# A change to a kernel

A Trainium2 kernel in raw Bass. Each change is traced through the code before it is run; then its result is given, and at the end why.

## The inputs

From the reference program:

~~~python
kernel_name = 'mk_seq_preln_d1_jaxref_r8_92be91'
_drawn_inputs = setup_inputs
def setup_inputs(seed: int=0):
    np.random.seed(seed)
    _w = jnp.asarray
    def _L0_attn_setup():
        import jax, jax.numpy as jnp
        import numpy as np
        B, L, D = (2, 256, 256)
        H, HK = (32, 8)
        HD = D // H
        W = 128
        key = jax.random.key(seed)
        ks = jax.random.split(key, 5)
        s = 1.0 / np.sqrt(D).astype(np.float32)
        return {'x': jax.random.normal(ks[0], (B, L, D), jnp.float32), 'wq': jax.random.normal(ks[1], (D, D), jnp.float32) * s, 'wk': jax.random.normal(ks[2], (D, HK * HD), jnp.float32) * s, 'wv': jax.random.normal(ks[3], (D, HK * HD), jnp.float32) * s, 'wo': jax.random.normal(ks[4], (D, D), jnp.float32) * s}
    _L0_attn_in = _L0_attn_setup()
    def _L0_ffn_setup():
        import jax, jax.numpy as jnp
        import numpy as np
        E, TOPK, H, I, NSH = (8, 2, 256, 640, 2)
        B, S = (2, 128)
        key = jax.random.key(seed)
        ks = jax.random.split(key, 8)
        sc = 0.02
        return {'x': jax.random.normal(ks[0], (B, S, H), dtype=jnp.float32), 'w_router': jax.random.normal(ks[1], (E, H), dtype=jnp.float32), 'wg': jax.random.normal(ks[2], (E, I, H), dtype=jnp.float32) * sc, 'wu': jax.random.normal(ks[3], (E, I, H), dtype=jnp.float32) * sc, 'wd': jax.random.normal(ks[4], (E, H, I), dtype=jnp.float32) * sc, 'sg': jax.random.normal(ks[5], (NSH, I, H), dtype=jnp.float32) * sc, 'su': jax.random.normal(ks[6], (NSH, I, H), dtype=jnp.float32) * sc, 'sd': jax.random.normal(ks[7], (NSH, H, I), dtype=jnp.float32) * sc}
    _L0_ffn_in = _L0_ffn_setup()
    _d = {'L0_attn_x': _L0_attn_in['x'], 'L0_attn_wq': _L0_attn_in['wq'], 'L0_attn_wk': _L0_attn_in['wk'], 'L0_attn_wv': _L0_attn_in['wv'], 'L0_attn_wo': _L0_attn_in['wo'], 'L0_ffn_w_router': _L0_ffn_in['w_router'], 'L0_ffn_wg': _L0_ffn_in['wg'], 'L0_ffn_wu': _L0_ffn_in['wu'], 'L0_ffn_wd': _L0_ffn_in['wd'], 'L0_ffn_sg': _L0_ffn_in['sg'], 'L0_ffn_su': _L0_ffn_in['su'], 'L0_ffn_sd': _L0_ffn_in['sd']}
    _x0 = _d['L0_attn_x']
    _d['L0_attn_x'] = jax.random.normal(jax.random.fold_in(jax.random.key(seed), 1), (2, 1024, 256), dtype=_x0.dtype)
    del _x0
    return _d
def setup_inputs(seed=0):
    import zlib
    import numpy as np
    out = dict(_drawn_inputs(seed))
    spreads = {}
    factors = {'L0_ffn_w_router': 3.41, 'L0_ffn_wg': 2.991, 'L0_ffn_wu': 2.963, 'L0_ffn_wd': 2.961}
    for name, (base, spread) in spreads.items():
        noise = np.random.default_rng([zlib.crc32(name.encode()), seed]).standard_normal(out[name].shape)
        drawn = base * np.exp(spread * noise) if base else spread * noise
        out[name] = jnp.asarray(drawn.astype(out[name].dtype))
    for name, factor in factors.items():
        out[name] = (out[name] * factor).astype(out[name].dtype)
    return out
~~~

## The kernel

This version passes the check below. Parts that the changes do not touch are left out, as marked.

~~~python
from contextlib import ExitStack
import numpy as np
import concourse.bass as bass
from concourse import mybir
P = 128
B, L, D = 2, 1024, 256
T = B * L
NT = T // P
H, KV, HD = 32, 8, 8
REP = H // KV
BAND = 128
E, TOPK, I, NSH = 8, 2, 640, 2
KD = D // P
KI = I // P
NC = 4
CT = T // NC
TPC = CT // P
NG = B * KV
# ... lines 19 to 21 left out
SCALE = 1.0 / float(np.sqrt(np.float32(HD)))
BOUNDED = 40.0
ROUNDING = 1.02
PARTS = 3
ROWS = PARTS * PARTS * HD
SHIFT_ROWS = 2
# ... lines 28 to 34 stand in the diff
BLOCKS, BW = KD + 1, 2 * I
assert KI * D == BW
WSLOTS = 4
PRODUCTS = ((0, 0), (0, 1), (1, 0))
# ... lines 39 to 41 left out
F32 = mybir.dt.float32
F32R = mybir.dt.float32r
BF16 = mybir.dt.bfloat16
I32 = mybir.dt.int32
# ... lines 46 to 77 stand in the diff
    shift_scr = nc.dram_tensor("shift_scr", [NG, SHIFT_ROWS, REP * KT, P], BF16).ap()
    w_scr = nc.dram_tensor("w_scr", [E * BLOCKS, P, 2, BW], F32).ap()
    o_scr = nc.dram_tensor("o_scr", [QC, NG, REP, 2 * HD, CT], F32).ap()
    xn_scr = nc.dram_tensor("xn_scr", [T + P, D], F32).ap()
    ctx = ExitStack()
    with ctx:
        def sb(name, shape, dt=F32):
            return ctx.enter_context(nc.sbuf_tensor(name, shape, dt))[tuple(slice(None) for _ in shape)]
        def sem(name):
            return ctx.enter_context(nc.semaphore(name))
        xres = sb("xres", [P, NT, D])
# ... lines 89 to 107 left out
        tile_ef = sb("tile_ef", [P, NTILE])
        tile_slot = sb("tile_slot", [P, NTILE], I32)
        tile_need = sb("tile_need", [P, NTILE], I32)
        tile_after = sb("tile_after", [P, NTILE], I32)
        tile_first = sb("tile_first", [P, NTILE])
        adds_before = sb("adds_before", [P, NTILE])
        last_pairs = sb("last_pairs", [P, 1], I32)
        tile_end = sb("tile_end", [P, E], I32)
        steps = sb("steps", [P, NTILE])
        tile_starts = sb("tile_starts", [P, NTILE + 1])
        prio = sb("prio", [P, NT, E])
# ... lines 119 to 124 stand in the diff
        fence = sb("fence", [P, 2 * WSLOT + ARENA])
        start = nc.sbuf_base - 4 * (2 * WSLOT + ARENA)
        def at(name, shape, dt, word):
            return nc.alloc_sbuf_tensor_at(name, shape, dt, offset=start + 4 * word)[tuple(slice(None) for _ in shape)]
        wr_all = at("wr_all", [P, WSLOTS, BLOCKS, 2, BW], F32R, 0)
        arena = at("arena", [P, ARENA], F32, 2 * WSLOT)
        X2, HSH = 2 * WSLOT, 2 * WSLOT + 2 * KD * T
        HR = 3
        x2T = at("x2T", [P, 2, KD, T], F32R, 2 * WSLOT + X2)
        hsh = at("hsh", [P, HR, 2, CT], F32R, 2 * WSLOT + HSH)
        w_staged = wr_all[:, 1, 1:3]
        parts = at("parts", [P, 2, 3, PARTS, CT], BF16, 0)
        top = [0]
        def carve(n):
            a = arena[:, top[0]:top[0] + n]
# ... lines 140 to 146 stand in the diff
        x1T = carve(2 * KD * CT).rearrange("p (s k t) -> p s k t", s=2, k=KD)
        rem = carve(2 * 3 * CT).rearrange("p (s m t) -> p s m t", s=2, m=3)
        assert top[0] <= ring_end
        top[0] = 0
        gqst = carve(REP * L // 2).bitcast(BF16).rearrange("p (h q) -> p h q", h=REP)
        gkst = carve(L // 2).bitcast(BF16)
        top[0] = WSLOT
        xnc = carve(TPC * D).rearrange("p (t d) -> p t d", d=D)
# ... lines 155 to 179 left out
        raw = at("raw", [P, 2, BW], F32, 2 * WSLOT + top[0])
# ... lines 181 to 184 left out
        vst = carve(2 * KT * 32).rearrange("p (s t c) -> p s t c", s=2, t=KT)
        qst = carve(2 * REP // 2 * L // 2).bitcast(BF16).rearrange("p (s h q) -> p s h q", s=2, h=REP // 2)
        kst = carve(2 * L // 2).bitcast(BF16).rearrange("p (s k) -> p s k", s=2)
# ... lines 188 to 200 left out
        osb = carve(QC * 512).rearrange("p (s q) -> p s q", s=QC)
# ... lines 202 to 209 left out
        ps = ctx.enter_context(nc.psum_tensor("ps", [P, 8, 512], F32))[:, :, :]
        w_in, const = sem("w_in"), sem("const")
        dve_step, pool_step = sem("dve_step"), sem("pool_step")
        a_xn, a_tp, a_xT, a_proj, a_v, a_vsb = (sem(n) for n in ("a_xn", "a_tp", "a_xT", "a_proj", "a_v", "a_vsb"))
        a_p0, a_rem, a_p1, a_p2 = (sem(n) for n in ("a_p0", "a_rem", "a_p1", "a_p2"))
        qk_stored = [sem("qk_stored0"), sem("qk_stored1")]
        shift_stored = sem("shift_stored")
        m_in, m_scores, m_free, m_t, m_shift = (sem(n) for n in ("m_in", "m_scores", "m_free", "m_t", "m_shift"))
# ... lines 218 to 224 stand in the diff
        r_exp, r_sel, r_rank, r_hot, r_table, r_tiles, r_index = (sem(n) for n in (
            "r_exp", "r_sel", "r_rank", "r_hot", "r_table", "r_tiles", "r_index"))
        w_raw, w_stored = [sem("w_raw0"), sem("w_raw1")], [sem("w_stored0"), sem("w_stored1")]
        w_hi, w_split, w_ready = sem("w_hi"), sem("w_split"), sem("w_ready")
        w_loaded = [sem(f"w_loaded{n}") for n in range(WSLOTS)]
        c_xlo, s_hi, s_split, e_xlo, e_hThi, r_pos, r_pos_hot, r_place = (sem(n) for n in (
            "c_xlo", "s_hi", "s_split", "e_xlo", "e_hThi", "r_pos", "r_pos_hot", "r_place"))
        s_gu, s_act, s_hid, s_down, s_out = (sem(n) for n in ("s_gu", "s_act", "s_hid", "s_down", "s_out"))
        e_in = [sem("e_in0"), sem("e_in1")]
        e_tx, e_xT, e_gu, e_act, e_hid, e_th, e_hT, e_mm, e_y = (sem(n) for n in (
            "e_tx", "e_xT", "e_gu", "e_act", "e_hid", "e_th", "e_hT", "e_mm", "e_y"))
        row_out = [sem(f"row_out{c}") for c in range(NC)]
        e_added = [sem("e_added0"), sem("e_added1")]
        y_free, now_ix = sem("y_free"), sem("now_ix")
        apart = sem("apart")
        ln_var, ln_sd = sem("ln_var"), sem("ln_sd")
        first_const, zero_ready, ident_ready = sem("first_const"), sem("zero_ready"), sem("ident_ready")
        x_in = [sem(f"x_in{c}") for c in range(NC)]
        a_sq, a_norm, u_norm, u_top, u_root, u_row, u_bias, u_flag = (sem(n) for n in (
            "a_sq", "a_norm", "u_norm", "u_top", "u_root", "u_row", "u_bias", "u_flag"))
        u_shift, u_step, a_normax = sem("u_shift"), sem("u_step"), sem("a_normax")
        band_ready = sem("band_ready")
# ... lines 247 to 249 left out
        A_DVE = A_LN
        C_DVE = 4 + TPC + 2 * TPC + 1 + TPC - 1
        QK_STORE = 16 * 3
        STACK_IN = 16 * 2 * PARTS
        PAIR_IN = 2 * (STACK_IN + 16)
        block = ctx.enter_context(nc.Block())
        def wait_apart(eng, what, value):
            eng.wait_ge(what, value)
            eng.sem_inc(apart, 1)
        def layernorm(eng, src, dst, base, n0, xn_done, round_):
            n = n0
            for t in range(TPC):
                nc.vector.bn_stats(stats[:, t, :], src(t)).then_inc(dve_step, 1)
                n += 1
            for t in range(TPC):
                wait_apart(eng, dve_step, base + n0 + t + 1)
                nc.vector.bn_aggr(meanvar[:, t, :], stats[:, t, :]).then_inc(dve_step, 1)
                n += 1
            eng.wait_ge(dve_step, base + n)
# ... lines 269 to 272 left out
            eng.wait_ge(dve_step, base + n)
# ... lines 274 to 291 left out
        def _(sp):
            for one in (*qk_stored, m_scores, shift_stored, *o_stored, c_proj, c_kept, m_shift, s_hid, s_out, e_xT,
                        e_hid, e_hT, e_y, e_xlo, e_mm, *w_stored, a_vsb, a_normax, c_lsb):
                sp.sem_inc(one, FIRST)
            sp.sem_inc(w_split, 2)
# ... lines 297 to 312 left out
            def load_stack(n, s):
                for half in range(2):
                    x0, r0 = half * (REP // 2 * L), half * HALF
                    for r, m in enumerate(PARTNERS):
                        sp.dma_start(qst[r0:r0 + m * HD, s, :, :],
                                     q_scr[0:m, ds(n, 1), :, x0:x0 + REP // 2 * L].rearrange("a o d x -> (o d) a x")) \
                            .then_inc(st_in[s], 16)
                        sp.dma_start(kst[r0:r0 + m * HD, s, :],
                                     k_scr[r, ds(n * HD, HD), :].unsqueeze(1).to_broadcast([HD, m, L])) \
                            .then_inc(st_in[s], 16)
                        r0 += m * HD
            for c in range(NC):
                b, qc = divmod(c, QC)
                for m in range(3):
                    sp.wait_ge(a_p2, c * 3 + m + 1)
                    r0, r = (b * (H * HD) + m * P, P) if m < 2 else (b * (KV * HD), KV * HD)
                    rows = (q_rows if m < 2 else k_scr)[:, r0:r0 + r, qc * CT:(qc + 1) * CT]
                    sp.dma_start(rows.rearrange("a r t -> r a t"), parts[0:r, qc, m, :, :]).then_inc(qk_stored[qc], 16)
# ... lines 331 to 337 left out
            def load_shift(n, s):
                for half in range(2):
                    r0, n0 = half * HALF + PAIR_ROWS, half * (REP // 2 * KT)
                    sp.dma_start(qst[r0:r0 + SHIFT_ROWS, s, :, :],
                                 shift_scr[ds(n, 1), :, n0:n0 + REP // 2 * KT, :]
                                 .rearrange("o a (h t) q -> (o a) h (t q)", h=REP // 2)).then_inc(st_in[s], 16)
            sp.wait_ge(u_flag, 1)
            with sp.If(sp.value_load(flag[0:1, 0:1], min_val=0, max_val=1) > 0):
                for qc in range(QC):
                    sp.wait_ge(qk_stored[qc], B * QK_STORE + FIRST)
                with sp.Fori(0, NG) as n:
                    sp.wait_ge(m_scores, n * (REP * KT) + FIRST)
# ... lines 350 to 353 left out
                sp.wait_ge(shift_stored, 32 + 16 * NG + FIRST)
                sp.wait_ge(m_scores, NG * REP * KT + FIRST)
# ... lines 356 to 367 left out
            def store_acc(n, qc):
                sp.wait_ge(acc_free, n * QC + (2 + qc + 1))
                for h in range(REP):
                    sp.dma_start(o_scr[qc, ds(n, 1), h, :, :].rearrange("o r t -> (o r) t"),
                                 osb[32 * h:32 * h + 2 * HD, qc, :]).then_inc(o_stored[qc], 16)
            def load_raw(n, blocks, first):
                for p in range(2):
                    sp.wait_ge(w_split, n * 2 + (p + 1))
                    sp.dma_start(raw[:, p, :], blocks[ds(n * 2 + (p - first), 1)].rearrange("o p n -> (o p) n")) \
                        .then_inc(w_raw[p], 16)
            def store_split(n):
                for p in range(2):
                    sp.wait_ge(w_split, n * 2 + (p + 3))
# ... lines 381 to 406 stand in the diff
                    for part, dst in ((0, numer), (1, denom)):
                        n0 = b * KV + k * (KV // 2)
                        sp.dma_start(dst[:, k, :], o_scr[qc, n0:n0 + KV // 2, :, part * HD:(part + 1) * HD, :]
# ... lines 410 to 416 stand in the diff
                sp.wait_ge(c_proj, c * 2 + FIRST)
                load_sums(c)
            sp.wait_ge(p_free, (NG + 1) * UNITS)
            for qc in range(QC):
                sp.wait_ge(o_stored[qc], 16 * REP * NG + FIRST)
            for p in range(2):
                sp.wait_ge(w_stored[p], 16 * SPLIT_PAIRS + FIRST)
            def load_expert(e):
                n = slot_of(e)
                for k in range(BLOCKS):
                    sp.dma_start(wr_all[:, n, k].rearrange("p w n -> p (w n)").bitcast(F32),
                                 w_scr[e * BLOCKS + k].rearrange("p w n -> p (w n)")).then_inc(w_loaded[n], 16)
                    sp.wait_ge(w_loaded[n], 16 * (e // WSLOTS * BLOCKS + k + 1))
                sp.sem_inc(w_ready, 1)
            load_expert(0)
            def store_rows(c):
                sp.wait_ge(s_out, c * TPC + TPC + FIRST)
                sp.dma_start(out[c * CT:(c + 1) * CT, :].rearrange("(t p) d -> p t d", p=P),
                             xres[:, c * TPC:(c + 1) * TPC, :]).then_inc(row_out[c], 16)
# ... lines 436 to 455 left out
        def _(pool):
            n = [0]
            def step(ins):
                n[0] += 1
                ins.then_inc(pool_step, 1)
                pool.wait_ge(pool_step, n[0])
            step(nc.gpsimd.memset(ident[:, :], 0.0))
            nc.gpsimd.affine_select(out=ident[:, :], in_=ident[:, :], compare_op=ALU.not_equal, fill=1.0, base=0,
                                    pattern=[[-1, P]], channel_multiplier=1).then_inc(ident_ready, 1)
# ... lines 465 to 469 left out
            for w, rows in enumerate((REP * HD, HD)):
                step(nc.gpsimd.affine_select(out=headsum[:, w, :], in_=headsum[:, w, :], compare_op=ALU.is_ge, fill=0.0,
                                             base=0, pattern=[[-rows, 32]], channel_multiplier=1))
                nc.gpsimd.affine_select(out=headsum[:, w, :], in_=headsum[:, w, :], compare_op=ALU.is_ge, fill=0.0,
                                        base=rows - 1, pattern=[[rows, 32]], channel_multiplier=-1) \
# ... lines 475 to 477 left out
            nc.gpsimd.memset(qst[:, :, :, :].bitcast(F32), 0.0).then_inc(const, 1)
            nc.gpsimd.memset(kst[:, :, :], 1.0).then_inc(const, 1)
            nc.gpsimd.memset(ones_row[:, :], 1.0).then_inc(const, 1)
            step(nc.gpsimd.memset(before[:, :], 1.0))
            nc.gpsimd.affine_select(out=before[:, :], in_=before[:, :], compare_op=ALU.is_gt, fill=0.0, base=0,
                                    pattern=[[1, P]], channel_multiplier=-1).then_inc(const, 1)
# ... lines 484 to 487 left out
            nc.gpsimd.iota(adds_before[:, :].rearrange("p (i a) -> p i a", a=2), [[16, NTILE // 2], [16, 2]], base=0,
                           channel_multiplier=0, allow_small_or_imprecise_dtypes=True).then_inc(const, 1)
# ... lines 490 to 495 left out
            nc.gpsimd.iota(tile_starts[:, :], [[P, NTILE + 1]], base=0, channel_multiplier=0,
# ... lines 497 to 499 left out
            nc.gpsimd.iota(prio[:, :, :], [[0, NT], [-1, E]], base=E, channel_multiplier=0,
                           allow_small_or_imprecise_dtypes=True).then_inc(const, 1)
            wide = (2 * KT - 1) * P
            step(nc.gpsimd.memset(bandmask[:, :], MASKED))
            step(nc.gpsimd.affine_select(out=bandmask[:, :], in_=bandmask[:, :], compare_op=ALU.is_gt, fill=0.0,
                                         base=(KT - 1) * P, pattern=[[-1, wide]], channel_multiplier=1))
# ... lines 506 to 521 stand in the diff
            def gather(j, p, n):
                need = pool.value_load(tile_need[0:1, ds(j, 1)], min_val=1, max_val=E)
                wait_apart(pool, w_ready, need)
                stage(now_from[:, p:p + 1], slot_from[:, ds(j, 1)], n)
# ... lines 526 to 528 left out
            def add(j, i, p, n):
                pool.wait_ge(e_y, j + 1 + FIRST)
                stage(now_to[:, p:p + 1], slot_to[:, ds(j, 1)], n)
                after = pool.value_load(tile_after[0:1, ds(j, 1)], min_val=16, max_val=16 * (NTILE // 2 + 1))
                wait_apart(pool, e_added[1 - p], after)
# ... lines 534 to 538 left out
                pool.sem_inc(y_free, 1)
# ... lines 540 to 554 left out
                    gather(j + 4, p, i * 4 + (p * 2 + 5))
                    add(j, i, p, i * 4 + (p * 2 + 6))
            pairs = for_pairs(pool, 2, pair_rows)
            for j in range(4):
# ... lines 559 to 565 stand in the diff
            def xT1_out(c):
                act.wait_ge(a_tp, c + 1)
                for k in range(KD):
                    nc.scalar.copy(x1T[:, c % 2, k, :], ps[:, k, :]).then_inc(a_xT, 1)
            def first_parts(c):
                qc = c % QC
                act.wait_ge(qk_stored[qc], c // QC * QK_STORE + FIRST)
                for m in range(3):
                    r = P if m < 2 else KV * HD
                    act.wait_ge(a_proj, c * 3 + m + 1)
                    nc.scalar.copy(parts[0:r, qc, m, 0, :], ps[0:r, 2 + m, :]).then_inc(a_p0, 1)
                    act.wait_ge(a_p0, c * 3 + m + 1)
                    nc.scalar.activation(squares[0:r, qc, m, :], parts[0:r, qc, m, 0, :], ACT.Square).then_inc(a_sq, 1)
                    act.wait_ge(a_rem, c * 3 + m + 1)
                    nc.scalar.copy(parts[0:r, qc, m, 1, :], rem[0:r, qc, m, :]).then_inc(a_p1, 1)
            for dst, w in ((wq_sb, wq), (wk_sb, wk), (wv_sb, wv), (wo_sb, wo), (wr_sb, wr)):
                act.dma_start(dst, w.rearrange("(k p) n -> p k n", p=P)).then_inc(w_in, 16)
# ... lines 583 to 588 left out
                    xT1_out(c + 1)
                if c + 2 < NC:
                    root(c + 3)
            act.wait_ge(u_top, 1)
# ... lines 593 to 605 stand in the diff
                    nc.scalar.copy(x2T[:, 0, k, ds(c * CT, CT)], ps[:, 6 + k, :]).then_inc(c_xT, 1)
                act.dma_start(xn_scr[ds(c * CT, CT), :].rearrange("(t p) d -> p t d", p=P), xnc).then_inc(c_kept, 16)
            STEPS = NSH * KI
            def shared(c, more):
# ... lines 610 to 624 left out
            nc.scalar.activation(rt[:, 0, :, :], logits[:, :, :], ACT.Exp, scale=-1.0).then_inc(r_exp, 1)
# ... lines 626 to 640 left out
            def pair(i):
                for p in range(2):
                    j = i * 2 + p
                    hT_out(j, p)
                    gate(j + 1, 1 - p)
                    xT_out(j + 2, p)
# ... lines 647 to 652 left out
        def _(dve):
            dve.sem_inc(m_free, 2)
            dve.sem_inc(a_p1, 3)
            dve.sem_inc(acc_free, 2)
            dve.sem_inc(y_free, 1)
# ... lines 658 to 661 left out
            def last_parts(c):
                b, qc = divmod(c, QC)
                for m in range(3):
                    r = P if m < 2 else KV * HD
                    dve.wait_ge(a_p0, c * 3 + m + 1)
                    nc.vector.tensor_tensor(rem[0:r, qc, m, :], ps[0:r, 2 + m, :], parts[0:r, qc, m, 0, :],
                                            ALU.subtract).then_inc(a_rem, 1)
                    dve.wait_ge(a_p1, c * 3 + (m + 1 + 3))
                    nc.vector.tensor_tensor(parts[0:r, qc, m, 2, :], rem[0:r, qc, m, :], parts[0:r, qc, m, 1, :],
                                            ALU.subtract).then_inc(a_p2, 1)
# ... lines 672 to 704 left out
            nc.vector.tensor_copy(shift_fill, ps[:, 7, 128:129].to_broadcast([P, 512])).then_inc(u_bias, 1)
            base = NC * A_DVE
            dve.wait_ge(u_flag, 2)
            with dve.If(dve.value_load(flag[0:1, 0:1], min_val=0, max_val=1) > 0):
                dve.wait_ge(band_ready, 1)
                with dve.Fori(0, NG) as g:
                    for q in range(REP * KT):
                        wait_apart(dve, m_scores, g * (REP * KT) + (q + 1) + FIRST)
                        w0 = (KT - 1 - q % KT) * P
                        nc.vector.tensor_tensor_reduce(
                            out=maxjunk[:, q % 2, :], in0=ps[:, 2 * (q % 2):2 * (q % 2) + 2, :].rearrange("p b n -> p (b n)"),
                            in1=bandmask[:, w0:w0 + L], scale=1.0, scalar=-3.0e38, op0=ALU.add, op1=ALU.max,
# ... lines 717 to 719 left out
                    nc.vector.tensor_scalar(shift[0:REP * KT, 0, :], ps[0:REP * KT, 7, 0:P], -1.0, None, ALU.mult) \
                        .then_inc(m_step, 1)
                    dve.wait_ge(m_step, g + 1)
                    nc.vector.scalar_tensor_tensor(out=shift[0:REP * KT, 1, :], in0=ps[0:REP * KT, 7, 0:P], scalar=-1.0,
                                                   in1=shift[0:REP * KT, 0, :], op0=ALU.mult, op1=ALU.subtract) \
                        .then_inc(m_shift, 1)
# ... lines 726 to 759 stand in the diff
            INVERT = 4
            def invert(c, i):
                if i == 0:
                    dve.wait_ge(c_in, c * 64 + 64)
                n = CT // INVERT
                nc.vector.reciprocal(denom[:, :, i * n:(i + 1) * n], denom[:, :, i * n:(i + 1) * n]).then_inc(dve_step, 1)
            def normalize(c):
                dve.wait_ge(dve_step, c * C_DVE + (first_base + INVERT))
# ... lines 768 to 780 left out
            def xT_copy(c):
# ... lines 782 to 785 left out
                nc.vector.tensor_tensor(x2T[:, 1, :, ds(c * CT, CT)], xTc, x2T[:, 0, :, ds(c * CT, CT)].bitcast(F32),
                                        ALU.subtract).then_inc(c_xlo, 1)
# ... lines 788 to 793 left out
            def shared(c, more, routing=()):
                if more:
                    invert(c + 1, 0)
                for q in range(STEPS):
# ... lines 798 to 801 left out
                    nc.vector.tensor_tensor(hsh[:, q % HR, 1, :], hsf[:, q % 2, :], hsh[:, q % HR, 0, :].bitcast(F32),
                                            ALU.subtract).then_inc(s_split, 1)
# ... lines 804 to 807 left out
                    if more and q == 4:
                        new_rows(c + 1)
                    if more and q == 7:
                        xT_copy(c + 1)
                    if more and q == 9:
                        logits_out(c + 1)
                    if not more and q < len(routing):
                        routing[q]()
                dve.wait_ge(s_down, c + 1)
# ... lines 817 to 826 stand in the diff
            with dve.Fori(0, NC - 1) as c:
                shared(c, True)
            base += NC * C_DVE
            count = [base]
# ... lines 831 to 834 left out
            score, eq, first, second, s2, sel, pre = (rt[:, i] for i in range(1, 8))
# ... lines 836 to 873 left out
            def count_tiles():
# ... lines 875 to 880 left out
                pair = [end0, end1]
# ... lines 882 to 889 left out
            def place():
# ... lines 891 to 961 left out
            def xT_low(j, p):
                dve.wait_ge(e_xT, j + 1 + FIRST)
                nc.vector.tensor_tensor(xsT[:, p, 1], ps[:, 7, 0:D].rearrange("p (k t) -> p k t", k=KD),
                                        xsT[:, p, 0].bitcast(F32), ALU.subtract).then_inc(e_xlo, 1)
# ... lines 966 to 992 left out
        def _(pe):
# ... lines 994 to 1036 left out
            with pe.If(pe.value_load(flag[0:1, 0:1], min_val=0, max_val=1) > 0):
                with pe.Fori(0, NG) as n:
                    pe.wait_ge(m_in, n * STACK_IN + STACK_IN)
                    for h in range(REP):
                        for qt in range(KT):
                            q = h * KT + qt
                            pe.wait_ge(m_free, n * (REP * KT) + (q + 1))
                            for half in range(2):
                                last = nc.tensor.matmul(ps[:, 2 * (q % 2) + half, :], gqst[0:ROWS, h, qt * P:(qt + 1) * P],
                                                        gkst[0:ROWS, half * 512:(half + 1) * 512], start=True, stop=True)
                            last.then_inc(m_scores, 1)
                    pe.wait_ge(m_free, n * (REP * KT) + (REP * KT + 2))
# ... lines 1049 to 1098 stand in the diff
                pe.wait_ge(c_lsb, c + FIRST)
                for t in range(TPC):
                    for k in range(KD):
                        last = nc.tensor.matmul(ps[:, 6 + t // 2, t % 2 * D:(t % 2 + 1) * D],
# ... lines 1103 to 1120 left out
            def ranks():
# ... lines 1122 to 1124 left out
                nc.tensor.matmul(ps[:, 7, 0:NT * E], onesb[:, :], sel, start=True, stop=True).then_inc(r_rank, 1)
# ... lines 1126 to 1146 left out
            def shared_down(c, q):
                if q == 0:
                    pe.wait_ge(s_out, c * TPC + FIRST)
# ... lines 1150 to 1159 left out
            def shared(c, more):
# ... lines 1161 to 1180 left out
            pe.wait_ge(w_split, (E + NSH) * BLOCKS + 2)
# ... lines 1182 to 1185 left out
            def routed_xT(j, p, half):
                pe.wait_ge(e_in[p], half * 16 + 16)
# ... lines 1188 to 1240 left out
            def pair_of_tiles(i):
# ... lines 1242 to 1246 left out
                _, slot_3 = routed_rest(j + 1, 1, lambda: slot_2, i + 1, lambda: slot_tile(j + 3))
                routed_down(j + 1, 1, slot_1)
                routed_up_first(j + 3, 1, slot_3)
            pe.wait_ge(s_out, NC * TPC + FIRST)
# ... lines 1251 to 1256 left out
def kernel(**inputs):
# ... lines 1258 to 1277 left out
    args = [nc.dram_tensor(k, v.shape, mybir.dt.from_np(v.dtype), kind="ExternalInput").ap() for k, v in arrays.items()]
    args.append(nc.dram_tensor("out", (T + P, D), F32, kind="ExternalOutput").ap())
# ... lines 1280 to 1282 left out
~~~

## The check

Each version is built for the chip and then run in the instruction-level simulator with its race detector on. The run must end, and the outputs must be finite and agree with the reference within bounds. A version can fail by a data race, a semaphore race, a deadlock, NaN or inf, wrong values, a read of memory that it has not written, or a refusal by the build. The simulator fills memory that was never written with NaN and refuses most reads of bytes that still belong to an earlier tile.

## Change 1, to the kernel above

~~~diff
--- before.py
+++ after.py
@@ -28,7 +28,6 @@
 PARTNERS = (3, 2, 2)
 PAIR_ROWS = HD * sum(PARTNERS)
 HALF = P // 2
-HEAD_ORDER = (0, 2, 1, 3)
 assert PAIR_ROWS + SHIFT_ROWS <= HALF
 NTILE = TOPK * T // P + E
 NSLOT = NTILE * P
@@ -46,32 +45,71 @@
 U32 = mybir.dt.uint32
 ds = bass.ds
 QC, KT = L // 512, L // P
-UNITS = QC * KT
-CHUNKS = UNITS * REP
-GROUP = 3
-GROUPS = [(c, min(GROUP, CHUNKS - c)) for c in range(0, CHUNKS, GROUP)]
-NGR = len(GROUPS)
 FIRST = 1
-RING = 24
+QP, QW = L // (2 * P), 2 * P
+RING = 12
+BUFS = 3
 LAG = 3
 def slot_of(e):
     return (e + 2) % WSLOTS
-def unit_of(c):
-    return c // REP
-def last_group(u):
-    return (u * REP + REP - 1) // GROUP
-def masked_tiles(u):
-    qc, kt = divmod(u, KT)
-    return [(qt - qc * TPC, qt == kt) for qt in (kt, kt + 1) if qc * TPC <= qt < (qc + 1) * TPC]
-MASK_OPS = sum(len(masked_tiles(u)) for u in range(UNITS))
-def masks_until(u):
-    return sum(len(masked_tiles(v)) for v in range(u + 1))
-def freed_by(k):
-    c, m = GROUPS[k]
-    back = [(0, unit_of(a - RING)) if a >= RING else (1, unit_of(a + (CHUNKS - 1 - a) // RING * RING))
-            for a in range(c, c + m)]
-    same = [u for b, u in back if b == 0]
-    return (0, max(same)) if same else (1, max(u for _, u in back))
+def tiles_of(a):
+    masked = [2 * a, 2 * a - 1 if a else 2, 2 * a + 1]
+    return masked + [kt for kt in range(KT) if kt not in masked]
+UNIT = [(a, kt) for a in range(QP) for kt in tiles_of(a)]
+UNITS = len(UNIT)
+def source_of(a):
+    return a * KT
+def below_of(a):
+    return a * KT + 1
+def own_of(a):
+    return a * KT + 2
+SOURCES = [source_of(a) for a in range(1, QP)]
+EXP_NO = {k: i for i, k in enumerate(k for k in range(UNITS) if k not in SOURCES)}
+NEXP = len(EXP_NO)
+MERGE_NO = {own_of(0): 0}
+for _a in range(1, QP):
+    MERGE_NO[below_of(_a)], MERGE_NO[own_of(_a)] = 2 * _a - 1, 2 * _a
+NMERGE = len(MERGE_NO)
+def buffers():
+    buf, turn = [], [0, 1, 2]
+    for k in range(UNITS):
+        if k % KT == 3 and k // KT in (1, 3):
+            i, j = (k - 3) % BUFS, (k - 2) % BUFS
+            turn[i], turn[j] = turn[j], turn[i]
+        buf.append(turn[k % BUFS])
+    return buf
+BUF = buffers()
+SLOT = [k % RING for k in range(UNITS)]
+def tenant_before(k, place):
+    for v in range(k - 1, -1, -1):
+        if place[v] == place[k]:
+            return 0, v
+    for v in range(UNITS - 1, -1, -1):
+        if place[v] == place[k]:
+            return 1, v
+def value_order():
+    order, at = [], [[] for _ in range(UNITS)]
+    for a in range(QP):
+        x = a * KT
+        for j, units in ((x + 3, (x + 1, x + 3)), (x + 6, (x,)), (x + 7, (x + 2, x + 4)), (x + 9, (x + 5, x + 6)), (x + 11, (x + 7,))):
+            order += units
+            back, j = divmod(j, UNITS)
+            for u in units:
+                if j == 3 and back:
+                    at[j].insert(0, (back, u))
+                else:
+                    at[j].append((back, u))
+    for j in range(UNITS):
+        at[j].sort(key=lambda v: (-v[0], order.index(v[1])))
+    return {k: i for i, k in enumerate(order)}, at
+VALUE_NO, VALUES_AT = value_order()
+MASK_OPS = 3 + 4 * (QP - 1)
+def masks_before(k):
+    a, kt = UNIT[k]
+    m = 3 + 4 * (a - 1)
+    if a == 0:
+        return {0: 2, 1: 3}.get(kt)
+    return {below_of(a): m + 2, source_of(a): m + 3, own_of(a): m + 4}.get(k)
 def build(nc, x, wq, wk, wv, wo, wr, wexp, wsh, out):
     q_scr = nc.dram_tensor("q_scr", [PARTS, NG, HD, REP * L], BF16).ap()
     k_scr = nc.dram_tensor("k_scr", [PARTS, NG * HD, L], BF16).ap()
@@ -119,6 +157,8 @@
         selb = sb("selb", [P, NT, E], BF16)
         before = sb("before", [P, P], BF16)
         onesb = sb("onesb", [P, P], BF16)
+        keep_own = sb("keep_own", [P, P])
+        keep_below = sb("keep_below", [P, P])
         WEXP = BLOCKS * BW
         WSLOT = 2 * WEXP
         ARENA = 29952
@@ -140,7 +180,7 @@
             top[0] += n
             assert top[0] <= ARENA, top[0]
             return a
-        prob = carve(RING * 512).rearrange("p (c q) -> p c q", c=RING)
+        prob = carve(RING * REP * QW).rearrange("p (c h q) -> p c h q", c=RING, h=REP)
         ring_end = top[0]
         top[0] = 0
         xn1 = carve(2 * TPC * D).rearrange("p (s t d) -> p s t d", s=2, d=D)
@@ -218,7 +258,7 @@
         m_step = sem("m_step")
         st_in = [sem("st_in0"), sem("st_in1")]
         s_ready, s_free, masked, p_free, acc_free = (sem(n) for n in ("s_ready", "s_free", "masked", "p_free", "acc_free"))
-        v_staged = sem("v_staged")
+        v_staged, merged, keep_ready = sem("v_staged"), sem("merged"), sem("keep_ready")
         o_stored = [sem("o_stored0"), sem("o_stored1")]
         c_in, c_oT, c_proj, c_xn, c_kept, c_tp = (sem(n) for n in ("c_in", "c_oT", "c_proj", "c_xn", "c_kept", "c_tp"))
         c_xT, c_xTc, c_lg, c_lsb = (sem(n) for n in ("c_xT", "c_xTc", "c_lg", "c_lsb"))
@@ -381,26 +421,31 @@
                     sp.dma_start(w_scr[ds(n * 2 + p, 1)].rearrange("o p w n -> (o p) (w n)"),
                                  w_staged[:, p].rearrange("p w n -> p (w n)").bitcast(F32)).then_inc(w_stored[p], 16)
             SPLIT_PAIRS = E * BLOCKS // 2
-            def pair_io(n, s, split, more):
-                if split == "experts":
+            def load_next(n):
+                if isinstance(n, int) and n >= SPLIT_PAIRS:
+                    load_raw(n, wsh, E * BLOCKS)
+                else:
                     load_raw(n, wexp, 0)
-                elif split == "shared":
-                    load_raw(n, wsh, E * BLOCKS)
+            def group_io(n, s, split, following, more):
                 store_acc(n, 0)
+                if split:
+                    store_split(n)
+                if following:
+                    load_next(n + 1)
                 if more:
-                    sp.wait_ge(s_ready, n * NGR + NGR)
+                    sp.wait_ge(s_ready, n * UNITS + UNITS)
                     load_pair(n + 2, s)
-                if split == "experts":
-                    store_split(n)
                 store_acc(n, 1)
             sp.wait_ge(band_ready, 1)
+            load_next(0)
             for qc in range(QC):
                 sp.wait_ge(qk_stored[qc], B * QK_STORE + FIRST)
-            with sp.Fori(0, SPLIT_PAIRS // 2) as it:
+            LOOPED = SPLIT_PAIRS // 2 - 1
+            with sp.Fori(0, LOOPED) as it:
                 for s in range(2):
-                    pair_io(it * 2 + s, s, "experts", True)
-            for n in range(SPLIT_PAIRS, NG - 1):
-                pair_io(n, n % 2, "shared", n + 2 < NG)
+                    group_io(it * 2 + s, s, True, True, True)
+            for n in range(2 * LOOPED, NG - 1):
+                group_io(n, n % 2, n < SPLIT_PAIRS, n + 1 < NG - 1, n + 2 < NG)
             def load_sums(c):
                 b, qc = divmod(c, QC)
                 for k in range(KD):
@@ -410,7 +455,7 @@
                                      .rearrange("n h d t -> (n h) d t")).then_inc(c_in, 16)
             sp.wait_ge(o_stored[0], 16 * REP * KV + FIRST)
             load_sums(0)
-            pair_io(NG - 1, 1, None, False)
+            group_io(NG - 1, 1, False, False, False)
             for c in range(1, NC):
                 b, qc = divmod(c, QC)
                 sp.wait_ge(o_stored[qc], 16 * REP * KV * (b + 1) + FIRST)
@@ -506,16 +551,38 @@
             nc.gpsimd.affine_select(out=bandmask[:, :], in_=bandmask[:, :], compare_op=ALU.is_ge, fill=0.0,
                                     base=BAND - (KT - 1) * P, pattern=[[1, wide]], channel_multiplier=-1) \
                 .then_inc(band_ready, 1)
+            for keep, own in ((keep_own, True), (keep_below, False)):
+                step(nc.gpsimd.memset(keep[:, :], 1.0))
+                nc.gpsimd.affine_select(out=keep[:, :], in_=keep[:, :], compare_op=ALU.is_ge if own else ALU.is_gt, fill=0.0,
+                                        base=0, pattern=[[-1 if own else 1, P]], channel_multiplier=1 if own else -1) \
+                    .then_inc(keep_ready, 1)
+            def keep_part(dst, src, own):
+                nc.gpsimd.affine_select(
+                    out=dst, in_=src, compare_op=ALU.is_ge if own else ALU.is_gt, fill=0.0, base=0,
+                    pattern=[[0, REP], [-1 if own else 1, P]], channel_multiplier=1 if own else -1).then_inc(masked, 1)
+            def exp_done(n, k):
+                wait_apart(pool, s_free, n * NEXP + (BUFS + EXP_NO[k] + 1))
+            def mask_pair(n, a):
+                left, right = slice(0, P), slice(P, QW)
+                both, own = prob[:, SLOT[source_of(a)]], prob[:, SLOT[own_of(a)]]
+                if a == 0:
+                    exp_done(n, source_of(a))
+                    keep_part(both[:, :, left], both[:, :, left], True)
+                else:
+                    below = prob[:, SLOT[below_of(a)]]
+                    back, v = tenant_before(source_of(a), SLOT)
+                    pool.wait_ge(p_free, n * UNITS + (UNITS * (1 - back) + VALUE_NO[v] + 1))
+                    exp_done(n, below_of(a))
+                    keep_part(both[:, :, left], below[:, :, left], True)
+                    wait_apart(pool, masked, n * MASK_OPS + (3 + 4 * (a - 1) + 1))
+                    keep_part(below[:, :, left], below[:, :, left], False)
+                exp_done(n, own_of(a))
+                keep_part(both[:, :, right], own[:, :, right], False)
+                wait_apart(pool, masked, n * MASK_OPS + (3 + 4 * (a - 1) + 3 if a else 2))
+                keep_part(own[:, :, right], own[:, :, right], True)
             with pool.Fori(0, NG) as n_:
-                for u in range(UNITS):
-                    for qt, own in masked_tiles(u):
-                        wait_apart(pool, s_free, n_ * NGR + (2 + last_group(u) + 1))
-                        c0 = u * REP % RING
-                        ap = prob[:, c0:c0 + REP, qt * P:(qt + 1) * P]
-                        last = nc.gpsimd.affine_select(
-                            out=ap, in_=ap, compare_op=ALU.is_ge if own else ALU.is_gt, fill=0.0, base=0,
-                            pattern=[[0, REP], [-1 if own else 1, P]], channel_multiplier=1 if own else -1)
-                        last.then_inc(masked, 1)
+                for a in range(QP):
+                    mask_pair(n_, a)
             def stage(dst, src, n):
                 nc.gpsimd.tensor_copy(dst, src).then_inc(now_ix, 1)
                 wait_apart(pool, now_ix, n)
@@ -559,7 +626,7 @@
                 add(pairs * 2 + j, pairs + j // 2, j % 2, pairs * 4 + (j + 5))
         @block.scalar
         def _(act):
-            act.sem_inc(s_free, 2)
+            act.sem_inc(s_free, BUFS)
             def root(n):
                 act.wait_ge(ln_var, n)
                 nc.scalar.activation(rstd[:, :], rstd[:, :], ACT.Sqrt).then_inc(ln_sd, 1)
@@ -593,13 +660,20 @@
             nc.scalar.activation(norm_row[0:1, 3:4], norm_row[0:1, 2:3], ACT.Sqrt).then_inc(u_root, 1)
             act.sem_inc(p_free, UNITS)
             for n in range(NG):
-                for k, (c, m) in enumerate(GROUPS):
-                    back, u = freed_by(k)
-                    act.wait_ge(p_free, n * UNITS + (UNITS * (1 - back) + u + 1))
-                    act.wait_ge(s_ready, n * NGR + (k + 1))
-                    nc.scalar.activation(
-                        prob[:, c % RING:c % RING + m, :], ps[:, 3 * (k % 2):3 * (k % 2) + m, :], ACT.Exp,
-                        scale=SCALE).then_inc(s_free, 1)
+                for k in EXP_NO:
+                    back, v = tenant_before(k, SLOT)
+                    act.wait_ge(p_free, n * UNITS + (UNITS * (1 - back) + VALUE_NO[v] + 1))
+                    act.wait_ge(s_ready, n * UNITS + (k + 1))
+                    if k in MERGE_NO:
+                        act.wait_ge(merged, n * NMERGE + (MERGE_NO[k] + 1))
+                    score = ps[:, 2 * BUF[k]:2 * BUF[k] + 2, :]
+                    if k == source_of(0):
+                        nc.scalar.activation(prob[:, SLOT[k], :, 0:P],
+                                             score.rearrange("p b (h q) -> p (b h) q", q=QW)[:, :, 0:P], ACT.Exp,
+                                             scale=SCALE).then_inc(s_free, 1)
+                    else:
+                        nc.scalar.activation(prob[:, SLOT[k], :, :].rearrange("p h q -> p (h q)"),
+                                             score.rearrange("p b x -> p (b x)"), ACT.Exp, scale=SCALE).then_inc(s_free, 1)
             def x2_out(c):
                 act.wait_ge(c_tp, c + 1)
                 for k in range(KD):
@@ -726,34 +800,59 @@
             def stage_values(g, s):
                 nc.vector.tensor_copy(vst[:, s, :, :], vaug[:, ds(g, 1), :, :].rearrange("p o t c -> p (o t) c")) \
                     .then_inc(v_staged, 1)
-            def pair_out(g, s, more):
-                for qc in range(QC):
-                    dve.wait_ge(p_free, g * UNITS + (UNITS + (qc + 1) * KT))
-                    dve.wait_ge(o_stored[qc], g * (16 * REP) + FIRST)
-                    nc.vector.tensor_copy(osb[:, qc, :], ps[:, 6 + qc, :]).then_inc(acc_free, 1)
-                if more:
-                    stage_values(g + 2, s)
-            def split(n, into, stored):
-                for p in range(2):
-                    hi, lo = into(p)
-                    dve.wait_ge(w_raw[p], n * 16 + 16)
-                    wait_apart(dve, w_stored[p], n * 16 + FIRST if stored is None else stored)
-                    nc.vector.tensor_copy(hi, raw[:, p, :]).then_inc(w_hi, 1)
-                    dve.wait_ge(w_hi, n * 2 + (p + 1))
-                    nc.vector.tensor_tensor(lo, raw[:, p, :], hi.bitcast(F32), ALU.subtract).then_inc(w_split, 1)
+            def acc_out(g, qc):
+                dve.wait_ge(p_free, g * UNITS + (UNITS + (qc + 1) * (UNITS // QC)))
+                dve.wait_ge(o_stored[qc], g * (16 * REP) + FIRST)
+                nc.vector.tensor_copy(osb[:, qc, :], ps[:, 6 + qc, :]).then_inc(acc_free, 1)
+            def half_of(k, right):
+                part = slice(P, QW) if right else slice(0, P)
+                return ps[:, 2 * BUF[k]:2 * BUF[k] + 2, :].rearrange("p b (h q) -> p (b h) q", q=QW)[:, :, part]
+            def merge_left(g, a):
+                wait_apart(dve, s_ready, g * UNITS + (below_of(a) + 1))
+                nc.vector.copy_predicated(half_of(below_of(a), False),
+                                          keep_own[:, :].bitcast(I32).unsqueeze(1).to_broadcast([P, REP, P]),
+                                          half_of(source_of(a), False)).then_inc(merged, 1)
+            def merge_right(g, a):
+                if a == 0:
+                    wait_apart(dve, s_free, g * NEXP + (BUFS + EXP_NO[source_of(a)] + 1))
+                wait_apart(dve, s_ready, g * UNITS + (own_of(a) + 1))
+                nc.vector.copy_predicated(half_of(own_of(a), True),
+                                          keep_below[:, :].bitcast(I32).unsqueeze(1).to_broadcast([P, REP, P]),
+                                          half_of(source_of(a), True)).then_inc(merged, 1)
+            def merge_pair(g, a):
+                merge_left(g, a)
+                merge_right(g, a)
+            def split(n, p, into, stored):
+                hi, lo = into(p)
+                dve.wait_ge(w_raw[p], n * 16 + 16)
+                wait_apart(dve, w_stored[p], n * 16 + FIRST if stored is None else stored)
+                nc.vector.tensor_copy(hi, raw[:, p, :]).then_inc(w_hi, 1)
+                dve.wait_ge(w_hi, n * 2 + (p + 1))
+                nc.vector.tensor_tensor(lo, raw[:, p, :], hi.bitcast(F32), ALU.subtract).then_inc(w_split, 1)
             SPLIT_PAIRS = E * BLOCKS // 2
             def shared_place(n, p):
                 j, block = divmod(n * 2 + p - E * BLOCKS, BLOCKS)
                 return wr_all[:, j, block, 0, :], wr_all[:, j, block, 1, :]
+            def group(g, s, into, stored, more):
+                split(g, 0, into, stored)
+                merge_pair(g, 1)
+                split(g, 1, into, stored)
+                merge_pair(g, 2)
+                acc_out(g, 0)
+                merge_pair(g, 3)
+                merge_right(g + 1, 0)
+                acc_out(g, 1)
+                if more:
+                    stage_values(g + 2, s)
             stage_values(0, 0)
             stage_values(1, 1)
+            dve.wait_ge(keep_ready, 2)
+            merge_right(0, 0)
             with dve.Fori(0, SPLIT_PAIRS // 2) as it:
                 for s in range(2):
-                    split(it * 2 + s, lambda p: (w_staged[:, p, 0, :], w_staged[:, p, 1, :]), None)
-                    pair_out(it * 2 + s, s, True)
+                    group(it * 2 + s, s, lambda p: (w_staged[:, p, 0, :], w_staged[:, p, 1, :]), None, True)
             for n in range(SPLIT_PAIRS, NG - 1):
-                split(n, lambda p: shared_place(n, p), 16 * SPLIT_PAIRS + FIRST)
-                pair_out(n, n % 2, n + 2 < NG)
+                group(n, n % 2, lambda p: shared_place(n, p), 16 * SPLIT_PAIRS + FIRST, n + 2 < NG)
             def x_rows(c, t):
                 return xres[:, ds(c * TPC + t, 1), :].rearrange("p o d -> p (o d)")
             first_base = base
@@ -817,10 +916,16 @@
                 for t in range(TPC):
                     nc.vector.tensor_tensor(x_rows(c, t), x_rows(c, t), ps[:, 4 + t // 2, t % 2 * D:(t % 2 + 1) * D],
                                             ALU.add).then_inc(s_out, 1)
-            for i in range(INVERT):
-                invert(0, i)
+            merge_pair(NG - 1, 1)
+            merge_pair(NG - 1, 2)
+            acc_out(NG - 1, 0)
+            invert(0, 0)
+            invert(0, 1)
+            merge_pair(NG - 1, 3)
+            invert(0, 2)
+            invert(0, 3)
             normalize(0)
-            pair_out(NG - 1, 1, False)
+            acc_out(NG - 1, 1)
             new_rows(0)
             xT_copy(0)
             logits_out(0)
@@ -1049,50 +1154,67 @@
                     pe.wait_ge(m_shift, n + FIRST)
                     nc.tensor.transpose(ps[0:REP * KT, 7, 0:P], rowmax[:, :], ident[:, :]).then_inc(m_t, 1)
                 pe.wait_ge(m_shift, NG + FIRST)
-            def scores(n, s, half, k):
+            def scores(n, s, turn, k):
                 if k == 0:
-                    pe.wait_ge(st_in[s], half * PAIR_IN + PAIR_IN)
-                pe.wait_ge(s_free, n * NGR + (k + 1))
-                c0, m = GROUPS[k]
-                for c in range(c0, c0 + m):
-                    u, i = divmod(c, REP)
-                    qc, kt = divmod(u, KT)
-                    half, h = divmod(HEAD_ORDER[i], REP // 2)
+                    pe.wait_ge(st_in[s], turn * PAIR_IN + PAIR_IN)
+                back, v = tenant_before(k, BUF)
+                if v in EXP_NO:
+                    pe.wait_ge(s_free, n * NEXP + (BUFS - back * NEXP + EXP_NO[v] + 1))
+                if v in (source_of(a) for a in range(QP)):
+                    a = UNIT[v][0]
+                    pe.wait_ge(merged, n * NMERGE + (MERGE_NO[own_of(a)] + 1))
+                a, kt = UNIT[k]
+                for half in range(2):
                     r0 = half * HALF
-                    last = nc.tensor.matmul(ps[:, 3 * (k % 2) + c - c0, :], kst[r0:r0 + HALF, s, kt * P:(kt + 1) * P],
-                                            qst[r0:r0 + HALF, s, h, qc * 512:(qc + 1) * 512], start=True, stop=True)
+                    last = nc.tensor.matmul(ps[:, 2 * BUF[k] + half, :], kst[r0:r0 + HALF, s, kt * P:(kt + 1) * P],
+                                            qst[r0:r0 + HALF, s, :, a * QW:(a + 1) * QW], start=True, stop=True)
                 last.then_inc(s_ready, 1)
-            def values(n, s, u):
-                qc, kt = divmod(u, KT)
-                pe.wait_ge(s_free, n * NGR + (2 + last_group(u) + 1))
-                if masked_tiles(u):
-                    pe.wait_ge(masked, n * MASK_OPS + masks_until(u))
-                if u == 0:
+            def values(n, s, k):
+                a, kt = UNIT[k]
+                qc, no = a // 2, VALUE_NO[k]
+                if k in EXP_NO:
+                    pe.wait_ge(s_free, n * NEXP + (BUFS + EXP_NO[k] + 1))
+                if masks_before(k):
+                    pe.wait_ge(masked, n * MASK_OPS + masks_before(k))
+                if no == 0:
                     pe.wait_ge(v_staged, n + 1)
-                if kt == 0:
+                if no % (UNITS // QC) == 0:
                     pe.wait_ge(acc_free, n * QC + (qc + 1))
                 for h in range(REP):
-                    last = nc.tensor.matmul(ps[32 * h:32 * h + 32, 6 + qc, :], vst[:, s, kt, :],
-                                            prob[:, (u * REP + HEAD_ORDER.index(h)) % RING, :], start=(kt == 0), stop=(kt == KT - 1))
+                    last = nc.tensor.matmul(ps[32 * h:32 * h + 32, 6 + qc, a % 2 * QW:(a % 2 + 1) * QW], vst[:, s, kt, :],
+                                            prob[:, SLOT[k], h, :], start=(no % KT == 0), stop=(no % KT == KT - 1))
                 last.then_inc(p_free, 1)
-            def pair(n, half, s, last):
-                u = 0
-                for k in range(NGR):
-                    ahead = k + LAG
-                    if ahead < NGR:
-                        scores(n, s, half, ahead)
-                    elif not last:
-                        scores(n + 1, 1 - s, half + s, ahead - NGR)
-                    while u < UNITS and last_group(u) == k:
-                        values(n, s, u)
-                        u += 1
+            def turn_of(n, s, turn, j, before, after):
+                ahead = j + LAG
+                if ahead < UNITS:
+                    scores(n, s, turn, ahead)
+                elif after:
+                    scores(n + 1, 1 - s, turn + s, ahead - UNITS)
+                for back, k in VALUES_AT[j]:
+                    if not back:
+                        values(n, s, k)
+                    elif before:
+                        values(n - 1, 1 - s, k)
+            SPILL = 1 + max(j for j in range(UNITS) if any(back for back, _ in VALUES_AT[j]))
+            def group(n, s, turn):
+                for j in range(SPILL, UNITS):
+                    turn_of(n, s, turn, j, True, True)
+                for j in range(SPILL):
+                    turn_of(n + 1, 1 - s, turn + s, j, True, True)
             for k in range(LAG):
                 scores(0, 0, 0, k)
+            for j in range(SPILL):
+                turn_of(0, 0, 0, j, False, True)
             with pe.Fori(0, NG // 2 - 1) as it:
-                pair(it * 2, it, 0, False)
-                pair(it * 2 + 1, it, 1, False)
-            pair(NG - 2, NG // 2 - 1, 0, False)
-            pair(NG - 1, NG // 2 - 1, 1, True)
+                group(it * 2, 0, it)
+                group(it * 2 + 1, 1, it)
+            group(NG - 2, 0, NG // 2 - 1)
+            for j in range(SPILL, UNITS):
+                turn_of(NG - 1, 1, NG // 2 - 1, j, True, False)
+            for j in range(SPILL):
+                for back, k in VALUES_AT[j]:
+                    if back:
+                        values(NG - 1, 1, k)
             pe.wait_ge(acc_free, 2 + NG * QC)
             def project(c):
                 pe.wait_ge(c_oT, c + 1)
~~~

### Trace

1. Inventory of the diff.
- Constants: `UNIT` becomes 4 query pairs × 8 key tiles = 32 units of 256 queries × 4 heads. `RING` is 12, `BUFS` is 3, `HEAD_ORDER` goes.
- Tables: `EXP_NO`, `MERGE_NO`, `BUF`, `SLOT`, `VALUE_NO`, `VALUES_AT`, `masks_before`.
- SBUF: `keep_own`, `keep_below`, reshaped `prob`.
- Semaphores: `merged`, `keep_ready`.
- SP: raw loads run one pair ahead, `store_split` moves.
- Pool: keep masks, `mask_pair`.
- ACT: one exp per non-source unit, and half of one for source 0.
- DVE: `copy_predicated` merges in PSUM, splits spread between them, new tail order.
- PE: `scores`, `values` and a software pipeline with spill.

2. Meaning of the masks. The old code kept key >= query in tile qt=kt and query > key in qt=kt+1. For pair a, the left half needs key tile 2a with keep_own and 2a-1 with keep_below. The right half needs 2a with keep_below and 2a+1 with keep_own. The two masks are complements, so one exp of the merged tile holds both. `keep_part(both left, below left, True)` and then `below` with False separate them, and the right half does the same with `own`. For a=0 the left has no below tile; source 0's left is exponentiated directly. Unit 1 (key tile 2) is plain, and `masks_before(1)` gives None. The values agree.

3. Space. `prob` is 12·4·256 = 12288 words, equal to the old 24·512, so `ring_end` stands. The keep tiles add 1024 bytes. The total cannot be formed, since many allocations are left out.

4. PSUM buffers. The turn is [0,1,2], then [2,1,0] from unit 11, then [1,2,0] from 27. Sources 8, 16, 24 lie in buffers 2, 1, 2; belows 9, 17, 25 in 0, 0, 1; owns 10, 18, 26 in 1, 2, 0. The three differ in each pair. Buffers take banks 0-5 and accumulators 6 and 7. Can a score overwrite a source too early? Sources 0, 8, 16, 24 are followed by 3, 12, 19, 28, which wait `merged` for the own merge. Source 0 has an exp too, and both waits are present. Group wrap: unit 0 follows 29, so the wait is 29n+3-29+27 = 29n+1; units 1 and 2 give 29n+2 and 29n+3. The initial 3 meets them at n=0.

5. Merge numbering. `MERGE_NO` is 2:0, 9:1, 10:2, 17:3, 18:4, 25:5, 26:6, and NMERGE is 7. DVE issues merge_right(0,0), then pairs 1, 2, 3 and merge_right(g+1,0), the same order. Group 15 gets its right merge from group 14 and its pairs from the tail.

6. Do ACT and DVE collide in a bank? `merge_right` for a=0 waits for exp of source 0, which reads buffer 0. For a>0, exp of below may run beside merge_right, but that touches only the source and own buffers. Exp of own waits for its merge. No shared bank remains.

7. Operand legality of `copy_predicated`: the data is the single PSUM tensor input, the mask is in SBUF as I32, and the output is 4-byte PSUM. The Trainium skill's one-PSUM-input limit is met. The view (b h) has step 256 over two banks, shape [128,4,128], matching the mask broadcast. `keep_ready` 2 precedes the first use.

8. Value order. VALUES_AT runs 3: 1,3; 6: 0; 7: 2,4; 9: 5,6; 11: 7,9,11; 14: 8; 15: 10,12; and so on. Units 29,30 spill to 1 and unit 31 to the front of 3. This is `VALUE_NO` order, so `p_free` counts identify units. SPILL is 4. The prelude does j 0-3 of group 0, the loop groups 0-13, then 14, then 15 with its spill of 29, 30, 31. Every value occurs once.

9. Accumulator flags. `start` is set at numbers 0, 8, 16, 24. Pairs 0 and 1 share bank 6 in different columns. By the Trainium skill's PSUM page, a starting matmul clears the bits of its whole bank × quadrant, not data. Pair 0 is finished at number 7, before pair 1 starts, so nothing is lost. `acc_out` waits for 16 or 32 values; number 0 waits `acc_free` 2n+1 and number 16 waits 2n+2. Both agree with the initial 2.

10. Ring slots. Source 8 waits for prior unit 20 (32n+21), source 16 for unit 4, source 24 for unit 12. Exp of 20 waits for source 8's value. Exp of next 0 waits for unit 24's value, number 26. Pool counts: a=0 uses 3 increments, others 4, total 15. Below needs m+2, source m+3, own m+4. In `3 + 4 * (a - 1) + 3 if a else 2` the conditional covers the whole sum, giving m+3 or 2. In-place masks follow the copies that read them.

11. Deadlock, middle trip. acc_out(g,0) needs number 15, at j=19, after scores 22. Scores 22 needs exp 19; scores 19 needs merge 18, done before acc_out. Merge pair 3 needs scores 26, at j=23, which does not need acc_out(g,0). merge_right(g+1,0) needs scores 2 of the next group at j=31 and exp 0 after value 24 at j=30. acc_out(g,1) needs unit 31 at next j=3, whose scores 3-6 need that merge, already issued. Is K/Q data present? load_pair(n+1) ran in group_io(n-1). No cycle.

12. Weights. load_next(n+1) waits `w_split` 2n+3+p, which is split(n,p). Store n waits the same split, and the next split waits `w_stored`. SP loops n=0-9, then 10-14, with experts below 12 and shared at 12-14. load_next(0) now precedes the `qk_stored` waits. Does `raw` overlap live phase-A bytes? It follows `u_flag` and `band_ready`; `parts` occupies words 0-4607, outside the arena, and `rem` lies under `ring_end`. The exact place of `raw` is in left-out lines, so this stays open. `w_staged` starts at word 10240, clear of `parts`.

13. Score matmuls write 512 columns in order (h q), head = 2·half+h, and values read `prob[:, SLOT, h]`. The halves are different row tiles but different banks. The 3-D moving operand [64,2,256] has 512 elements; whether the builder accepts it against a 2-D output is not shown.

14. Tail. load_sums(0) precedes group_io(15), so invert(0,0) before merge_pair(15,3) closes no loop. Four inverts still precede normalize, keeping the `dve_step` count.

15. No failing place is found. The riskiest access is the PSUM merge against the next score in the source's buffer, closed by `pe.wait_ge(merged, n * NMERGE + (MERGE_NO[own_of(a)] + 1))`. Space, the placement of `raw` and the builder's shape rules leave some doubt. The forecast is a pass.

Verdict before the run: it passes the check (chance of passing: 80 in 100).

### Result

The version passed the check. It also gave the right result on a Trainium2 chip.

## Why change 1 passed

A near version failed with a data race:

~~~text
PsumBankConflict: PSUM bank conflict (core 0): DVE READ(ps) and the earlier Activation READ(ps) both use PSUM bank 0, partitions 0-31, and nothing orders them: the earlier instruction is Activation instruction #55 and engine DVE is only synchronized with Activation instructions through #54.
Prior Instruction I-1553 : ACT Activation wait:S[s_ready]>=1 out=[dt.float32@arena_50_set:[[29952, 128], [256, 4], [1, 128]]] in=[dt.float32@ps_set:[[4096, 128], [256, 4], [1, 128]], 0, 0.3535533966440824, 0] func=ActivationFunctionType.Exp  update:S[s_free]++1
[cut]
~~~

From that version to this one:

~~~diff
--- before.py
+++ after.py
@@ -54,5 +54,5 @@
     return (e + 2) % WSLOTS
 def tiles_of(a):
-    masked = [2 * a] + ([2 * a - 1] if a else []) + [2 * a + 1]
+    masked = [2 * a, 2 * a - 1 if a else 2, 2 * a + 1]
     return masked + [kt for kt in range(KT) if kt not in masked]
 UNIT = [(a, kt) for a in range(QP) for kt in tiles_of(a)]
@@ -63,5 +63,5 @@
     return a * KT + 1
 def own_of(a):
-    return a * KT + (2 if a else 1)
+    return a * KT + 2
 SOURCES = [source_of(a) for a in range(1, QP)]
 EXP_NO = {k: i for i, k in enumerate(k for k in range(UNITS) if k not in SOURCES)}
@@ -92,7 +92,5 @@
     for a in range(QP):
         x = a * KT
-        ready = (x + 2, x + 3) if a == 0 else (x + 1, x + 3)
-        later = (x + 1, x + 4) if a == 0 else (x + 2, x + 4)
-        for j, units in ((x + 3, ready), (x + 6, (x,)), (x + 7, later), (x + 9, (x + 5, x + 6)), (x + 11, (x + 7,))):
+        for j, units in ((x + 3, (x + 1, x + 3)), (x + 6, (x,)), (x + 7, (x + 2, x + 4)), (x + 9, (x + 5, x + 6)), (x + 11, (x + 7,))):
             order += units
             back, j = divmod(j, UNITS)
@@ -816,4 +814,6 @@
                                           half_of(source_of(a), False)).then_inc(merged, 1)
             def merge_right(g, a):
+                if a == 0:
+                    wait_apart(dve, s_free, g * NEXP + (BUFS + EXP_NO[source_of(a)] + 1))
                 wait_apart(dve, s_ready, g * UNITS + (own_of(a) + 1))
                 nc.vector.copy_predicated(half_of(own_of(a), True),
~~~

The easiest place to break is the merge for pair 0. Source 0 in buffer 0 (banks 0 and 1) has two readers. ACT exponentiates its left half, under `if k == source_of(0):`. DVE reads its right half through `half_of(source_of(a), True)`. The columns are disjoint, but the banks are shared.

The Trainium skill's PSUM page gives the deciding rule: two engines in one bank and quadrant collide, reads against reads included. The message applies the same rule.

The near version's DVE waited only on `s_ready`. That shows that PE had written the scores, not that ACT had read them. The printed ACT instruction reads from offset 0 of `ps` with output `[256, 4], [1, 128]` and waits `s_ready>=1`, so it is source 0's exp. The message says DVE was synchronized only through ACT #54, one short of it. The DVE access is likely `merge_right(0, 0)`.

This version adds `wait_apart(dve, s_free, g * NEXP + (BUFS + EXP_NO[source_of(a)] + 1))`. At g=0 the target is 4: three initial increments plus that exp. Later groups need 29g+4, again exactly that exp.

Sources 8, 16 and 24 have no exp, so their merges need no such wait. Moving `own_of(0)` to unit 2 likely gives ACT unit 1 to work on meanwhile; it does not order the two reads.

The trace in hindsight. The forecast was right. Step 6 decided it: "merge_right for a=0 waits for exp of source 0, which reads buffer 0" names the pair that the near version left unordered. Step 15 ranked another access as riskiest, the next score in the source's buffer, which the `merged` wait does close.

Recounted and held: the buffers of sources, belows and owns, the 29n+1 to 29n+3 wrap waits, 15 mask operations, value 24 as number 26, and word 10240 for `w_staged`. 

The result settles three doubts. Space suffices, the place of `raw` did no harm (step 12 rested there on left-out lines), and the builder takes the [64,2,256] moving operand of step 13.

To carry over. When a change makes a second engine read a PSUM tile, check that it waits for the other reader's completion and not only for the writer's semaphore, even where the two readers use disjoint columns of the bank.
